# A change to a kernel

A Trainium2 kernel in Tile. Each change is traced through the code before it is run; then its result is given, and at the end why.

## The inputs

From the reference program:

~~~python
kernel_name = 'mk_seq_preln_d1_jaxref_r4_9ed6d1'
_drawn_inputs = setup_inputs
def setup_inputs(seed: int=0):
    np.random.seed(seed)
    _w = jnp.asarray
    def _L0_attn_setup():
        import jax, jax.numpy as jnp
        import numpy as np
        DIM = 256
        HEADS = 16
        DIM_HEAD = 64
        DIM_INNER = HEADS * DIM_HEAD
        def rms_norm(x, gamma):
            eps = 1e-12
            norm = jnp.maximum(jnp.linalg.norm(x, axis=-1, keepdims=True), eps)
            return x / norm * x.shape[-1] ** 0.5 * (gamma + 1.0)
        key = jax.random.key(seed)
        k1, k2, k3 = jax.random.split(key, 3)
        x = jax.random.normal(k1, (2, 512, DIM), dtype=jnp.float32)
        gamma = jnp.zeros((DIM,), dtype=jnp.float32)
        w_qkv = jax.random.normal(k2, (DIM, DIM_INNER * 3), dtype=jnp.float32) * DIM ** (-0.5)
        w_out = jax.random.normal(k3, (DIM_INNER, DIM), dtype=jnp.float32) * DIM_INNER ** (-0.5)
        return {'x': x, 'gamma': gamma, 'w_qkv': w_qkv, 'w_out': w_out}
    _L0_attn_in = _L0_attn_setup()
    def _L0_ffn_setup():
        import jax, jax.numpy as jnp
        import numpy as np
        NUM_EXPERTS = 8
        TOP_K = 2
        key = jax.random.key(seed)
        ks = jax.random.split(key, 4)
        B, S, H, F = (4, 1024, 256, 1024)
        x = jax.random.normal(ks[0], (B, S, H), dtype=jnp.float32)
        router_w = jax.random.normal(ks[1], (H, NUM_EXPERTS), dtype=jnp.float32) * 0.02
        w1 = jax.random.normal(ks[2], (H, F), dtype=jnp.float32) * 0.02
        b1 = jnp.zeros((F,), dtype=jnp.float32)
        w2 = jax.random.normal(ks[3], (F, H), dtype=jnp.float32) * 0.02
        b2 = jnp.zeros((H,), dtype=jnp.float32)
        return {'x': x, 'router_w': router_w, 'w1': w1, 'b1': b1, 'w2': w2, 'b2': b2}
    _L0_ffn_in = _L0_ffn_setup()
    _d = {'L0_attn_x': _L0_attn_in['x'], 'L0_attn_gamma': _L0_attn_in['gamma'], 'L0_attn_w_qkv': _L0_attn_in['w_qkv'], 'L0_attn_w_out': _L0_attn_in['w_out'], 'L0_ffn_router_w': _L0_ffn_in['router_w'], 'L0_ffn_w1': _L0_ffn_in['w1'], 'L0_ffn_b1': _L0_ffn_in['b1'], 'L0_ffn_w2': _L0_ffn_in['w2'], 'L0_ffn_b2': _L0_ffn_in['b2']}
    _x0 = _d['L0_attn_x']
    _d['L0_attn_x'] = jax.random.normal(jax.random.fold_in(jax.random.key(seed), 1), (8, 512, 256), dtype=_x0.dtype)
    del _x0
    return _d
def setup_inputs(seed=0):
    import zlib
    import numpy as np
    out = dict(_drawn_inputs(seed))
    spreads = {'L0_attn_gamma': (0.0, 0.416), 'L0_ffn_b1': (0.0, 0.1), 'L0_ffn_b2': (0.0, 0.1)}
    factors = {'L0_ffn_router_w': 8.0}
    for name, (base, spread) in spreads.items():
        noise = np.random.default_rng([zlib.crc32(name.encode()), seed]).standard_normal(out[name].shape)
        drawn = base * np.exp(spread * noise) if base else spread * noise
        out[name] = jnp.asarray(drawn.astype(out[name].dtype))
    for name, factor in factors.items():
        out[name] = (out[name] * factor).astype(out[name].dtype)
    return out
~~~

## The kernel

This version passes the check below.

~~~python
from contextlib import ExitStack
from math import log
import concourse.bass as bass
import concourse.tile as tile
from concourse import mybir
from concourse.bass import ts
from concourse.masks import make_identity
from concourse._compat import with_exitstack
F32 = mybir.dt.float32
F32R = mybir.dt.float32r
F16 = mybir.dt.float16
BF16 = mybir.dt.bfloat16
U32 = mybir.dt.uint32
AF = mybir.ActivationFunctionType
ALU = mybir.AluOpType
AX = mybir.AxisListType
PSUM = bass.MemoryType.PSUM
DRAM = bass.MemoryType.DRAM
HEADS = 16
DH = 64
LN_EPS = 1e-5
NORM_EPS = 1e-12
P = 128
LAG = 6
RING = 2
VW = 130
WARM = 80
EARLY = 6
HLB, HTB = 4, 6
XB = 3
class Ordered:
    def __init__(self, tc, engine, on=False):
        self.tc, self.engine, self.on, self.last = tc, engine, on, None
    def __getattr__(self, name):
        method = getattr(self.engine, name)
        def issue(*args, **kw):
            i = method(*args, **kw)
            if self.on:
                if self.last is not None:
                    self.tc.add_manual_dep(
                        i.ins, self.last.name,
                        mybir.DependencyInfo(
                            mybir.DependencyClass.NoSync, mybir.DependencyReason.DATA
                        ),
                        reason="order",
                    )
            self.last = i.ins
            return i
        return issue
class Core:
    def __init__(self, tc):
        nc = tc.nc
        self.tensor = Ordered(tc, nc.tensor, True)
        self.vector, self.scalar = Ordered(tc, nc.vector), Ordered(tc, nc.scalar)
        self.gpsimd, self.sync = Ordered(tc, nc.gpsimd), Ordered(tc, nc.sync)
    def keep_order(self, on):
        for e in (self.vector, self.scalar, self.gpsimd, self.sync):
            e.on = on
@with_exitstack
def preln_block(
    ctx: ExitStack,
    tc: tile.TileContext,
    x: bass.AP,
    gamma: bass.AP,
    w_qkv: bass.AP,
    w_out: bass.AP,
    router_w: bass.AP,
    w1: bass.AP,
    b1: bass.AP,
    w2: bass.AP,
    b2: bass.AP,
    out: bass.AP,
):
    nc = Core(tc)
    nc.keep_order(True)
    B, S, D = x.shape
    INNER = HEADS * DH
    NE = router_w.shape[1]
    NF = w1.shape[1] // P
    NT = S // P
    NC = D // P
    NP = HEADS // 2
    NTA = B * NT
    const = ctx.enter_context(tc.tile_pool(name="const", bufs=1))
    stat = ctx.enter_context(tc.tile_pool(name="stat", bufs=1))
    tiny = ctx.enter_context(tc.tile_pool(name="tiny", bufs=3))
    stage = ctx.enter_context(tc.tile_pool(name="stage", bufs=6))
    dram = ctx.enter_context(tc.tile_pool(name="dram", bufs=1, space=DRAM))
    xr = x.rearrange("b (t p) d -> b p t d", p=P)
    outr = out.rearrange("b (t p) d -> b p t d", p=P)
    xs = {}
    def load_x(b, queues=(nc.sync,)):
        xs[b] = const.tile([P, NT, D], F32, tag="x", name=f"x{b}", bufs=XB)
        for i, q in enumerate(queues):
            rows = ts(i, NT // len(queues))
            q.dma_start(out=xs[b][:, rows, :], in_=xr[b][:, rows, :])
    def staged(name, src, eng, shape=(NC, 512)):
        t = stage.tile([P, *shape], F32, tag="stage", name=name)
        eng.dma_start(out=t, in_=src)
        return t
    wqkv_r = w_qkv.rearrange("(c p) f -> p c f", p=P)
    load_x(0, (nc.sync, nc.scalar))
    gam = const.tile([P, NC], F32, name="gam")
    nc.sync.dma_start(out=gam, in_=gamma.rearrange("(c p) -> p c", p=P))
    raw = {}
    for name, off, eng in (
        ("q0", 0, nc.scalar), ("k0", INNER, nc.sync), ("v0", 2 * INNER, nc.sync),
        ("v1", 2 * INNER + 512, nc.sync), ("q1", 512, nc.sync), ("k1", INNER + 512, nc.sync),
    ):
        raw[name] = staged(f"w_{name}", wqkv_r[:, :, off : off + 512], eng)
    for b in range(1, XB):
        load_x(b)
    w_r = const.tile([P, NC, NE], F32, name="w_r")
    b_1 = const.tile([P, NF], F32, name="b_1")
    b_2 = const.tile([P, D], F32, name="b_2")
    def load_small():
        nc.sync.dma_start(out=w_r, in_=router_w.rearrange("(c p) e -> p c e", p=P))
        nc.sync.dma_start(out=b_1, in_=b1.rearrange("(c p) -> p c", p=P))
        nc.sync.dma_start(out=b_2, in_=b2.partition_broadcast(P))
    ident = const.tile([P, P], F32, name="ident")
    make_identity(tc.nc, ident)
    halves = const.tile([P, 2, NT], F32, name="halves")
    nc.vector.memset(halves[:, 0, :], -0.5)
    nc.vector.memset(halves[:, 1, :], 0.5)
    ones = const.tile([P, P], F32, name="ones")
    nc.vector.memset(ones, 1.0)
    gam1 = const.tile([P, NC], F32, name="gam1")
    first = const.tile([P, 1], F32, name="first")
    nc.scalar.activation(first, ones[:, 0:1], AF.Exp)
    wqk = [const.tile([P, NC, 2, INNER], F16, name=f"wqk{i}") for i in range(2)]
    wr = const.tile([P, NC, 2 * NE], F16, name="wr")
    w1s = const.tile([P, 2, NC, NF * P], F16, name="w1s")
    w2s = const.tile([P, 2, NF, D], F16, name="w2s")
    def split(hi, lo, src, f):
        nc.scalar.activation(hi, src, AF.Copy, scale=f)
        return lambda: nc.vector.scalar_tensor_tensor(lo, src, f, hi, ALU.mult, ALU.subtract)
    sums = {}
    def square(name, col, src, scale=1.0):
        junk = e_p.tile([P, 1024], BF16, tag="sq", name="junk", bufs=1)
        nc.scalar.activation(
            junk[:, 0 : src.shape[-1]], src, AF.Square, scale=scale,
            accum_out=sums[name][:, col[0], col[1] : col[1] + 1],
        )
    def new_sums(name, k, m):
        sums[name] = stat.tile([P, k, m], F32, name=f"sums_{name}")
    def total(name):
        _, k, m = sums[name].shape
        pn = bank("pn")[:, 0 : k * m]
        nc.tensor.matmul(
            pn, ones, sums[name].rearrange("p k m -> p (k m)"), start=True, stop=True
        )
        return pn.rearrange("p (k m) -> p k m", m=m)
    def added(name, pn):
        n2 = stat.tile([P, pn.shape[1]], F32, name=f"n2_{name}")
        nc.vector.tensor_reduce(n2, pn, AX.X, ALU.add)
        return n2
    def powers(name, n2):
        v, k = nc.vector, n2.shape[1]
        n = stat.tile([P, k], F32, name=f"n_{name}")
        v.tensor_scalar(n, n2, 1e-30, 1e36, ALU.max, ALU.min)
        u = stat.tile([P, k], U32, name=f"u_{name}")
        v.tensor_scalar(u, n.bitcast(U32), 23, None, ALU.logical_shift_right)
        v.tensor_scalar(u, u, 3, None, ALU.add)
        v.tensor_scalar(u, u, 1, None, ALU.logical_shift_right)
        s = stat.tile([P, k], U32, name=f"s_{name}")
        v.tensor_scalar(s, u, -1, 202, ALU.mult, ALU.add)
        v.tensor_scalar(s, s, 23, None, ALU.logical_shift_left)
        return s.bitcast(F32), u
    def inverses(name, u):
        v = nc.vector
        si = stat.tile(list(u.shape), U32, name=f"si_{name}")
        v.tensor_scalar(si, u, 52, None, ALU.add)
        v.tensor_scalar(si, si, 23, None, ALU.logical_shift_left)
        return si.bitcast(F32)
    factors = {}
    def with_gamma(name, s):
        f = stat.tile([P, 2, NC], F32, name=f"f_{name}")
        for i in range(2):
            nc.vector.tensor_scalar(f[:, i, :], gam1, s[:, i : i + 1], None, ALU.mult)
        return f
    def find_qk(half, n2):
        v = nc.vector
        s, u = powers(f"qk{half}", added(f"qk{half}", n2))
        factors["qk", half] = with_gamma(f"qk{half}", s)
        def rest():
            ab = stat.tile([P, 2], U32, name=f"ab_{half}")
            z = stat.tile([P, 1], U32, name=f"z_{half}")
            v.tensor_tensor(z, u[:, 0:1], u[:, 1:2], ALU.add)
            v.tensor_scalar(z, z, 101, 254, ALU.add, ALU.min)
            v.tensor_scalar(ab[:, 0:1], z, 1, None, ALU.logical_shift_right)
            v.tensor_tensor(ab[:, 1:2], z, ab[:, 0:1], ALU.subtract)
            v.tensor_scalar(ab, ab, 23, None, ALU.logical_shift_left)
            factors["out", half] = ab.bitcast(F32)
        return rest
    def find_v(n2):
        s, u = powers("v", added("v", n2))
        factors["v"] = with_gamma("v", s)
        factors["1/v"] = inverses("v", u)
    def find_o(n2):
        s, u = powers("o", added("o", n2))
        factors["o"] = s
        si = inverses("o", u)
        f = stat.tile([P, 2], F32, name="f_o")
        nc.vector.tensor_tensor(f, si[:, 0:2], factors["1/v"], ALU.mult)
        factors["1/ov"], factors["1/r"] = f, si[:, 2:3]
    def find_w(n2):
        v = nc.vector
        m = added("w", n2)
        v.tensor_scalar(m, m, 1e34, None, ALU.min)
        b2 = stat.tile([P, 1], F32, name="b2_w")
        v.tensor_scalar(b2, m[:, 1:2], 2.0, None, ALU.mult)
        v.scalar_tensor_tensor(m[:, 1:2], m[:, 0:1], 512.0, b2, ALU.mult, ALU.add)
        s, u = powers("w", m)
        si = inverses("w", u)
        f = stat.tile([P, 1], F32, name="f_w")
        v.tensor_tensor(f, si[:, 1:2], si[:, 2:3], ALU.mult)
        factors["w1"], factors["1/w1"] = s[:, 0:1], si[:, 0:1]
        factors["h"], factors["w2"], factors["1/hw2"] = s[:, 1:2], s[:, 2:3], f
    x2d = [dram.tile([P, NT, D], F32, tag=f"x2_{b}", name=f"x2_{b}") for b in range(B)]
    yTd = [dram.tile([P, NC, 2, S], F16, tag=f"yT_{b}", name=f"yT_{b}") for b in range(B)]
    comb = stat.tile([P, B, NT], F32, name="comb")
    with ExitStack() as att:
        work = att.enter_context(tc.tile_pool(name="work", bufs=1))
        e_p = att.enter_context(tc.tile_pool(name="e", bufs=3))
        hl_p = att.enter_context(tc.tile_pool(name="hl", bufs=HLB))
        o_p = att.enter_context(tc.tile_pool(name="o", bufs=2))
        ps_s = att.enter_context(tc.tile_pool(name="ps_s", bufs=2, space=PSUM))
        ps_o = att.enter_context(tc.tile_pool(name="ps_o", bufs=1, space=PSUM))
        ps_m = att.enter_context(tc.tile_pool(name="ps_m", bufs=3, space=PSUM))
        QK = [
            [work.tile([P, 2, S], F16, tag=f"{n}{r}", name=f"{n}{r}") for n in ("QT", "KT")]
            for r in range(RING)
        ]
        VT = [work.tile([P, HEADS, VW], F16, tag=f"VT{r}", name=f"VT{r}") for r in range(NT)]
        wv = [work.tile([P, NC, INNER], F16, name=f"wv{i}") for i in range(2)]
        wo = [work.tile([P, NP, D], F16, name=f"wo{i}") for i in range(2)]
        xnT, O, OT, po, hT = {}, {}, {}, {}, {}
        made = {}
        def done(*what):
            made[what] = made.get(what, 0) + 1
        def need(n, *what):
            assert made.get(what, 0) == n, (what, made.get(what))
        def bank(name):
            return ps_m.tile([P, S], F32, tag="pm", name=name)
        def part_qk(n, half, c):
            i = "qk".index(n)
            hi, lo = (w[:, c, i, ts(half, 512)] for w in wqk)
            return split(hi, lo, raw[f"{n}{half}"][:, c], factors["qk", half][:, i, c : c + 1])
        def squares(name, i, key):
            for c in range(NC):
                square(name, (i, c), raw[key][:, c, :], gam1[:, c : c + 1])
        def find(fn, *args):
            pn = total(args[-1])
            return None, lambda: fn(*args[:-1], pn)
        def find_rest(fn, *args):
            pn = total(args[-1])
            return None, lambda: fn(*args[:-1], pn)()
        def split_qk1(n, c):
            part_qk(n, 1, c)()
            done("wqk")
        def split_wv(c, j):
            cols = ts(j, 512)
            f = factors["v"][:, j, c : c + 1]
            split(wv[0][:, c, cols], wv[1][:, c, cols], raw[f"v{j}"][:, c, :], f)()
            done("wv", j)
        raw_o = {}
        def load_wo(j):
            wo_r = w_out.rearrange("(c p) d -> p c d", p=P)
            raw_o[j] = staged(f"w_o{j}", wo_r[:, ts(j, 4), :], nc.sync, (4, D))
        def square_wo(j):
            square("o", (j, 0), raw_o[j].rearrange("p c d -> p (c d)"))
        def square_wr():
            square("o", (2, 0), w_r.rearrange("p c e -> p (c e)"))
        def split_wo(k):
            j, c = divmod(k, 2)
            pairs = slice(2 * k, 2 * k + 2)
            split(
                wo[0][:, pairs, :], wo[1][:, pairs, :], raw_o[j][:, 2 * c : 2 * c + 2, :],
                factors["o"][:, j : j + 1],
            )()
            done("wo", j)
        def split_wr():
            split(wr[:, :, 0:NE], wr[:, :, NE : 2 * NE], w_r, factors["o"][:, 2:3])()
            done("wr")
        norm1, norm2 = {}, {}
        def new_norm(norm, b, tag):
            norm[b] = [tiny.tile([P, NT], F32, tag=f"{n}{tag}", name=n) for n in ("nm", "ssq")]
        def square_row(nm, ssq, xt, t):
            sq = e_p.tile([P, D], F32, tag="sq", name="sq", bufs=1)
            c = slice(t, t + 1)
            nc.scalar.activation(sq, xt[:, t, :], AF.Square, bias=nm[:, c], accum_out=ssq[:, c])
        def sums1(b, t):
            if b not in norm1:
                norm1[b] = [tiny.tile([P, NT, 2], F32, tag="mv", name="mv")]
            stats = tiny.tile([P, 6], F32, tag="stats", name="stats")
            nc.vector.bn_stats(stats, xs[b][:, t, :])
            nc.vector.bn_aggr(norm1[b][0][:, t, :], stats)
        def scale1(b):
            var = norm1[b][0][:, :, 1]
            t = tiny.tile([P, 2, NT], F32, tag="pow1", name="pow1")
            nc.vector.tensor_scalar_add(t[:, 0, :], var, LN_EPS)
            nc.vector.tensor_scalar(t[:, 1, :], var, float(D), 1e-30, ALU.mult, ALU.max)
            nc.gpsimd.tensor_tensor(t, t, halves, ALU.pow)
            norm1[b] += [None, t[:, 1, :], t[:, 0, :]]
        def scale1_rest(b):
            norm, rstd = norm1[b][2:]
            nc.vector.tensor_mul(norm, norm, rstd)
            nc.vector.tensor_scalar_max(norm, norm, NORM_EPS)
            nc.vector.reciprocal(norm, norm)
            nc.vector.scalar_tensor_tensor(norm, rstd, float(D) ** 0.5, norm, ALU.mult, ALU.mult)
        xn = {}
        def normalize(norm, b, t, tag):
            if t == 0:
                xn[tag, b] = work.tile([P, NT, D], F32, tag="xn", name=f"{tag}{b}")
            nm, _, sc = norm[b][:3]
            done("xn", tag, b)
            c = slice(t, t + 1)
            mean, op = (nm[:, t, 0:1], ALU.subtract) if tag == "x" else (nm[:, c], ALU.add)
            eng = nc.vector if (tag, b) == ("x", 0) else nc.gpsimd
            eng.tensor_scalar(
                xn[tag, b][:, t, :], xs[b][:, t, :], mean, sc[:, c], op, ALU.mult
            )
        def transpose_x(b, c):
            if c == 0:
                xnT[b] = work.tile([P, NC, 2, S], F16, tag="xnT", bufs=2, name=f"xnT{b}")
            pt = bank("pt")
            need(NT, "xn", "x", b)
            for t in range(NT):
                nc.tensor.transpose(pt[:, ts(t, P)], xn["x", b][:, t, ts(c, P)], ident)
            hi, lo = xnT[b][:, c, 0, :], xnT[b][:, c, 1, :]
            return (
                lambda: nc.scalar.copy(hi, pt),
                lambda: (nc.vector.tensor_tensor(lo, pt, hi, ALU.subtract), done("xnT", b)),
            )
        PARTS = ((0, 0), (1, 0), (0, 1))
        def make_v(b, t, j):
            pm = bank("pv")
            need(NC, "xnT", b)
            need(NC, "wv", j)
            assert b == 0 or made.get(("pv", b - 1), 0) >= 16 * (j + 1)
            k = 0
            for i, m in PARTS:
                for c in range(NC):
                    nc.tensor.matmul(
                        pm, xnT[b][:, c, i, ts(t, P)], wv[m][:, c, ts(j, 512)],
                        start=(k == 0), stop=(k == 3 * NC - 1),
                    )
                    k += 1
            vt = VT[t][:, 8 * j : 8 * j + 8, :]
            src = pm.rearrange("p (h e) -> p h e", e=DH)
            return (
                lambda: nc.scalar.copy(vt[:, :, 0:DH], src),
                lambda: (
                    nc.vector.tensor_tensor(
                        vt[:, :, DH + 2 : VW], src, vt[:, :, 0:DH], ALU.subtract
                    ),
                    done("v", b, j),
                ),
            )
        def project_qk(pair, n):
            b, p = divmod(pair, NP)
            need(NC, "xnT", b)
            if p >= NP // 2:
                need(2 * NC, "wqk")
            pm = bank("pqk")
            for k in range(3 * NC):
                c, (i, m) = k % NC, PARTS[k // NC]
                nc.tensor.matmul(
                    pm, wqk[m][:, c, n, ts(p, P)], xnT[b][:, c, i, :],
                    start=(k == 0), stop=(k == 3 * NC - 1),
                )
            dst = QK[pair % RING][n]
            hi, lo = dst[:, 0, :], dst[:, 1, :]
            def high():
                f = factors["out", p // (NP // 2)][:, n : n + 1]
                nc.scalar.activation(hi, pm, AF.Copy, scale=f)
            def low():
                f = factors["out", p // (NP // 2)][:, n : n + 1]
                nc.vector.scalar_tensor_tensor(lo, pm, f, hi, ALU.mult, ALU.subtract)
                done("qk", pair)
            return high, low
        def scores(n):
            pair, t = divmod(n, NT)
            need(2, "qk", pair)
            q, k = QK[pair % RING]
            ps = ps_s.tile([P, 2, S], F32, tag="ps", name="ps")
            for j, (i, m) in enumerate(PARTS):
                for h in range(2):
                    r = ts(h, DH)
                    nc.tensor.matmul(
                        ps[:, h, :], q[r, i, ts(t, P)], k[r, m, :], start=(j == 0), stop=(j == 2)
                    )
            mx = tiny.tile([P, 2], F32, tag="mx", name="mx", bufs=4)
            e = e_p.tile([P, 2, S], F32, tag="e", name="e")
            hl = hl_p.tile([P, 2, 2, S], F16, tag="hl", name="hl")
            hT[n] = hl_p.tile([P, 2, 2, NT, P], F16, tag="hT", name="hT", bufs=HTB)
            def top():
                nc.vector.tensor_reduce(mx, ps, AX.X, ALU.max, negate=True)
            def exp():
                for h in range(2):
                    nc.scalar.activation(e[:, h, :], ps[:, h, :], AF.Exp, bias=mx[:, h : h + 1])
            def high():
                nc.scalar.copy(hl[:, 0], e)
            def low():
                for h in range(2):
                    nc.gpsimd.tensor_tensor(hl[:, 1, h], e[:, h, :], hl[:, 0, h], ALU.subtract)
                nc.sync.dma_start(
                    out=hT[n].rearrange("p i h c q -> p (i h c) q"),
                    in_=hl.rearrange("p i h s -> p (i h s)"),
                    transpose=True,
                )
            return top, exp, high, low
        def weigh(n):
            pair, t = divmod(n, NT)
            b, p = divmod(pair, NP)
            need(NT, "v", b, p // 4)
            done("pv", b)
            if t % 2 == 0:
                po[n // 2] = ps_o.tile([P, 2, 2, DH + 1], F32, tag="po", name="po")
            dst, a = po[n // 2][:, t % 2], hT.pop(n)
            for h in range(2):
                for c in range(NT):
                    v = VT[c][:, 2 * p + h, :]
                    for i, w, m in ((0, v[:, 0 : DH + 1], DH + 1), (0, v[:, DH + 2 : VW], DH),
                                    (1, v[:, 0 : DH + 1], DH + 1)):
                        nc.tensor.matmul(
                            dst[:, h, 0:m], a[:, i, h, c, :], w,
                            start=(t % 2 == 0 and h == 0 and c == 0 and i == 0 and m == DH + 1),
                            stop=(t % 2 == 1 and h == 1 and c == NT - 1 and i == 1),
                            skip_group_check=True,
                        )
        def divide(k):
            pair, t = k // 2, k % 2 * 2
            rden = tiny.tile([P, 2, 2, 1], F32, tag="rden", name="rden")
            nc.vector.reciprocal(rden, po[k][:, :, :, DH : DH + 1])
            if t == 0:
                O[pair] = o_p.tile([P, NT, 2, DH], F32, tag="O", name=f"O{pair}")
            nc.vector.tensor_tensor(
                O[pair][:, t : t + 2], po.pop(k)[:, :, :, 0:DH],
                rden.to_broadcast([P, 2, 2, DH]), ALU.mult,
            )
            done("O", pair)
        def transpose_o(pair):
            need(2, "O", pair)
            pt = bank("pot")
            o = O.pop(pair).rearrange("p t h d -> p t (h d)")
            for t in range(NT):
                nc.tensor.transpose(pt[:, ts(t, P)], o[:, t, :], ident)
            OT[pair] = work.tile([P, 2, S], F16, tag="OT", name=f"OT{pair}", bufs=8)
            hi, lo = OT[pair][:, 0, :], OT[pair][:, 1, :]
            return (
                lambda: nc.scalar.copy(hi, pt),
                lambda: (
                    nc.vector.tensor_tensor(lo, pt, hi, ALU.subtract),
                    done("o", pair // 4),
                ),
            )
        def project(b, half, t):
            pm = bank("pp")
            need(NP // 2, "o", 2 * b + half)
            need(2, "wo", half)
            k = 0
            for i, m in PARTS:
                for p in range(half * NP // 2, (half + 1) * NP // 2):
                    o = OT[b * NP + p]
                    nc.tensor.matmul(
                        pm[:, :D], o[:, i, ts(t, P)], wo[m][:, p, :],
                        start=(k == 0), stop=(k == 3 * NP // 2 - 1),
                    )
                    k += 1
            xt, f = xs[b][:, t, :], factors["1/ov"][:, half : half + 1]
            if half == 0:
                return None, lambda: nc.vector.scalar_tensor_tensor(
                    xt, pm[:, :D], f, xt, ALU.mult, ALU.add
                )
            if t == 0:
                new_norm(norm2, b, 2)
            nm = norm2[b][0][:, t : t + 1]
            def add():
                nc.vector.scalar_tensor_tensor(
                    xt, pm[:, :D], f, xt, ALU.mult, ALU.add, accum_out=nm
                )
                nc.vector.tensor_scalar_mul(nm, nm, -1.0 / D)
                if t == NT - 1:
                    nc.gpsimd.dma_start(out=x2d[b], in_=xs[b])
            return None, add
        def square2(b, t):
            square_row(*norm2[b][:2], xs[b], t)
        def scale2(b):
            t = tiny.tile([P, NT], F32, tag="pow2", name="pow2")
            nc.vector.tensor_scalar(t, norm2[b][1], 1.0 / D, LN_EPS, ALU.mult, ALU.add)
            nc.gpsimd.tensor_tensor(t, t, halves[:, 0, :], ALU.pow)
            norm2[b].append(t)
        yTs, lgT = {}, {}
        def transpose_y(b, c):
            py = bank("py")
            need(NT, "xn", "y", b)
            for t in range(NT):
                nc.tensor.transpose(py[:, ts(t, P)], xn["y", b][:, t, ts(c, P)], ident)
            yT = work.tile([P, 2, S], F16, tag="yT", name=f"yT{b}_{c}", bufs=3)
            yTs[b, c] = yT
            hi, lo = yT[:, 0, :], yT[:, 1, :]
            def high():
                nc.scalar.copy(hi, py)
            def low():
                nc.vector.tensor_tensor(lo, py, hi, ALU.subtract)
                done("yT", b)
                nc.gpsimd.dma_start(out=yTd[b][:, c], in_=yT)
            return high, low
        def router_logits(b):
            pl = bank("pl")
            need(NC, "yT", b)
            need(1, "wr")
            for c in range(NC):
                yT = yTs.pop((b, c))
                nc.tensor.matmul(
                    pl[0 : 2 * NE, :], wr[:, c, :], yT[:, 0, :],
                    start=(c == 0), stop=False, skip_group_check=True,
                )
                nc.tensor.matmul(
                    pl[0:NE, :], wr[:, c, 0:NE], yT[:, 1, :],
                    start=False, stop=(c == NC - 1), skip_group_check=True,
                )
            lgT[b] = stage.tile([P, NC, S], F32, tag="stage", name="lgT")[0 : 2 * NE, 0, :]
            f = factors["1/r"][0 : 2 * NE, :]
            return lambda: nc.scalar.activation(lgT[b], pl[0 : 2 * NE, :], AF.Copy, scale=f), None
        def transpose_logits(b):
            pr = bank("pr")
            for t in range(NT):
                nc.tensor.transpose(
                    pr[:, ts(t, 2 * NE)], lgT[b][:, ts(t, P)], ident[0 : 2 * NE, 0 : 2 * NE]
                )
            lg = tiny.tile([P, NT, 2 * NE], F32, tag="lg", name="lg")
            lgs[b] = lg
            return None, lambda: nc.vector.tensor_copy(lg, pr[:, 0 : NT * 2 * NE])
        lgs = {}
        def route(b):
            prob = tiny.tile([P, NT, NE], F32, tag="prob", name="prob")
            one = tiny.tile([P, NT, 1], F32, tag="one", name="one")
            best = tiny.tile([P, NT, 8], F32, tag="best", name="best")
            tops, v = best[:, :, 0:2], nc.vector
            ones8 = one.to_broadcast([P, NT, NE])
            def best_of(t):
                v.max(best[:, t, :], prob[:, t, :])
            return [
                lambda: v.tensor_tensor(
                    prob, lgs[b][:, :, 0:NE], lgs[b][:, :, NE : 2 * NE], ALU.add
                ),
                lambda: v.tensor_reduce(one, prob, AX.X, ALU.max),
                lambda: v.tensor_tensor(prob, prob, ones8, ALU.subtract),
                lambda: nc.scalar.activation(prob, prob, AF.Exp),
                lambda: v.tensor_reduce(one, prob, AX.X, ALU.add),
                lambda: v.reciprocal(one, one),
                lambda: v.tensor_tensor(prob, prob, ones8, ALU.mult),
                lambda: [best_of(t) for t in range(NT)],
                lambda: v.tensor_reduce(one, tops, AX.X, ALU.add),
                lambda: v.reciprocal(one, one),
                lambda: v.tensor_tensor(tops, tops, one.to_broadcast([P, NT, 2]), ALU.mult),
                lambda: v.tensor_reduce(comb[:, b, :], tops, AX.X, ALU.add),
            ]
        routes = {}
        def route_step(b, k):
            if k == 0:
                routes[b] = route(b)
            routes[b][k]()
        def both(fn, *args):
            for part in fn(*args):
                if part is not None:
                    part()
        cold = e_p.tile([P, 256], F16, tag="sq", name="cold", bufs=1)
        nc.gpsimd.memset(cold, 0.0)
        warm = bank("warm")
        for i in range(WARM):
            nc.tensor.matmul(warm[:, 0:256], cold[:, 0:P], cold, start=True, stop=True)
        for r in range(NT):
            nc.gpsimd.memset(VT[r][:, :, DH : DH + 2], 1.0)
        for t in range(NT):
            sums1(0, t)
        nc.vector.tensor_scalar_add(gam1, gam, 1.0)
        scale1(0)
        for name, k, m in (("qk0", 2, NC), ("v", 2, NC), ("qk1", 2, NC), ("o", 3, 1), ("w", 3, 2)):
            new_sums(name, k, m)
        for i in range(2):
            squares("qk0", i, "qk"[i] + "0")
        scale1_rest(0)
        for t in range(NT):
            normalize(norm1, 0, t, "x")
        squares("v", 0, "v0")
        rest = find_qk(0, total("qk0"))
        parts = [transpose_x(0, c) for c in range(NC)]
        lows = [part_qk("q", 0, c) for c in range(NC)]
        for high, _ in parts:
            high()
        lows += [part_qk("k", 0, c) for c in range(NC)]
        for _, low in parts:
            low()
        for low in lows:
            low()
        rest()
        squares("v", 1, "v1")
        for high, low in [project_qk(0, n) for n in range(2)]:
            high()
            low()
        lows = [find(find_v, "v")[1]]
        NS = B * NP * NT
        units = {}
        def at(step, pos, fn, *args):
            step += pos == "d"
            units.setdefault((step, pos), []).append((fn, args))
        def square_w(n, j):
            i = (0, 2)[n - 1]
            t = raw_w[n, j].rearrange("p c d -> p (c d)")
            square("w", (i, j), t)
        def square_b1():
            square("w", (1, 0), b_1)
            nc.vector.memset(sums["w"][:, 1, 1:2], 0.0)
        raw_w = {}
        def load_w(n, j):
            if n == 1:
                src = w1.rearrange("(c p) f -> p c f", p=P)[:, :, ts(j, 512)]
                raw_w[n, j] = staged(f"w_1{j}", src, nc.sync)
            else:
                src = w2.rearrange("(c p) d -> p c d", p=P)[:, ts(j, 4), :]
                raw_w[n, j] = staged(f"w_2{j}", src, nc.sync, (4, D))
        def split_w(n, j, i):
            t = raw_w[n, j]
            if n == 1:
                cols = ts(j, 512)
                split(w1s[:, 0, i, cols], w1s[:, 1, i, cols], t[:, i, :], factors["w1"])()
            else:
                r, q = slice(4 * j + 2 * i, 4 * j + 2 * i + 2), slice(2 * i, 2 * i + 2)
                split(w2s[:, 0, r, :], w2s[:, 1, r, :], t[:, q, :], factors["w2"])()
        for c in range(NC):
            at(0, "e", split_wv, c, 0)
            at(1, "e", split_wv, c, 1)
            at(3, "e", split_qk1, "q", c)
            at(3, "e", split_qk1, "k", c)
        for i in range(2):
            at(1, "d", squares, "qk1", i, "qk"[i] + "1")
        at(2, "b", find_rest, find_qk, 1, "qk1")
        at(2, "d", load_small)
        for j in range(2):
            at(3 + j, "d", load_wo, j)
            at(5, "d", square_wo, j)
        at(5, "d", square_wr)
        at(6, "b", find, find_o, "o")
        at(7, "d", split_wr)
        for k in range(4):
            at(8 + k, "e", split_wo, k)
        for n in (1, 2):
            for j in range(2):
                at(18 + 4 * n + 2 * j, "d", load_w, n, j)
                at(28 + 4 * n + 2 * j, "d", square_w, n, j)
                for i in range(2):
                    at(34 + 16 * n + 8 * j + 4 * i, "e", split_w, n, j, i)
        at(39, "d", square_b1)
        at(44, "b", find, find_w, "w")
        for b in range(B):
            s0 = 16 * b
            for p in range(NP):
                at(s0 + 2 * p - 2, "a", project_qk, b * NP + p, 0)
                at(s0 + 2 * p - 2, "a", project_qk, b * NP + p, 1)
                if (b, p) != (B - 1, NP - 1):
                    at(s0 + 2 * p + 1 + LAG // 2 + 1, "b", transpose_o, b * NP + p)
            for t in range(NT):
                at(s0 + (13, 13, 15, 15)[t], "a", project, b, 0, t)
                at(s0 + (3, 3, 9, 9)[t] if b else (5, 5, 7, 9)[t], "a", make_v, b, t, 1)
                at(s0 + (-5, -5, 1, 1)[t] if b else 1, "a", make_v, b, t, 0)
            if b + 1 < B:
                at(s0 + 2, "d", scale1, b + 1)
                at(s0 + 4, "d", scale1_rest, b + 1)
                for t in range(NT):
                    at(s0 + (21, 21, 23, 23)[t], "a", project, b, 1, t)
                    at(s0 + 21 + t, "d", square2, b, t)
                    at(s0 + t // 2, "d", sums1, b + 1, t)
                    at(s0 + 4 + t // 2, "d", normalize, norm1, b + 1, t, "x")
                at(s0 + 25, "d", scale2, b)
                for t in range(NT):
                    at(s0 + 27 + t // 2, "d", normalize, norm2, b, t, "y")
                if b + XB < B:
                    at(s0 + 30, "d", load_x, b + XB)
                for c in range(NC):
                    at(s0 + 30 + 2 * c, "b", transpose_y, b, c)
                    at(s0 + 6 + 2 * c, "b", transpose_x, b + 1, c)
                at(s0 + 34, "b", router_logits, b)
                at(s0 + 36, "b", transpose_logits, b)
                for k in range(12):
                    at(s0 + (38, 38, 38, 39, 40, 40, 40, 40, 41, 41, 41, 41)[k], "d", route_step, b, k)
        del units[-2, "a"]
        def run(step, pos):
            later = []
            for fn, args in units.pop((step, pos), []):
                parts = fn(*args)
                if parts and pos in "ab":
                    later.append(parts)
            return later
        def finish(later):
            for parts in later:
                for part in parts:
                    if part is not None:
                        part()
        yT, x2, hs, res, wide = {}, {}, {}, {}, {}
        def load_y(b):
            yT[b] = []
            both_c = work.tile([P, NC, 2, S], F16, tag="xnT", bufs=2, name=f"y_{b}")
            for c in range(NC):
                t = both_c[:, c]
                nc.sync.dma_start(out=t, in_=yTd[b][:, c])
                yT[b].append(t)
        def load_x2(b):
            x2[b] = hl_p.tile([P, NT, D], F32, tag="hl", name=f"x2s_{b}")
            nc.sync.dma_start(out=x2[b], in_=x2d[b])
        def expand(b, f):
            if b % 2:
                if f % 2 == 0:
                    wide[b, f // 2] = work.tile(
                        [P, 2, 2, S], F16, tag=f"VT{f // 2}", name=f"h{b}_{f}"
                    )
                t = wide[b, f // 2][:, f % 2]
            elif f < NT:
                t = work.tile([P, 2, S], F16, tag=f"{('QT', 'KT')[f % 2]}{f // 2}", name=f"h{b}_{f}")
            else:
                t = work.tile([P, 2, S], F16, tag="OT", name=f"h{b}_{f}", bufs=8)
            hs[b, f] = t[:, 0, :], t[:, 1, :]
            ph = ps_s.tile([P, 2, S], F32, tag="ps", name="ph")[:, 0, :]
            k = 0
            for i, m in PARTS:
                for c in range(NC):
                    nc.tensor.matmul(
                        ph, w1s[:, m, c, ts(f, P)], yT[b][c][:, i, :],
                        start=(k == 0), stop=(k == 3 * NC - 1),
                    )
                    k += 1
            h = e_p.tile([P, S], F32, tag="e", name="h")
            hi, lo = hs[b, f]
            def gelu():
                nc.scalar.activation(
                    h, ph, AF.Gelu_apprx_tanh, bias=b_1[:, f : f + 1], scale=factors["1/w1"]
                )
                nc.scalar.activation(hi, h, AF.Copy, scale=factors["h"])
            return gelu, lambda: nc.vector.scalar_tensor_tensor(
                lo, h, factors["h"], hi, ALU.mult, ALU.subtract
            )
        def contract(b, t):
            if t == 0:
                res[b] = hl_p.tile([P, NT, D], F32, tag="hl", name=f"res{b}")
            pf = bank("pf")
            k = 0
            for f in range(NF):
                for i, m in PARTS:
                    nc.tensor.matmul(
                        pf[:, :D], hs[b, f][i][:, ts(t, P)], w2s[:, m, f, :],
                        start=(k == 0), stop=(k == 3 * NF - 1),
                    )
                    k += 1
            r = res[b][:, t, :]
            nc.vector.scalar_tensor_tensor(
                r, pf[:, :D], factors["1/hw2"], b_2, ALU.mult, ALU.add
            )
            nc.vector.scalar_tensor_tensor(
                r, r, comb[:, b, t : t + 1], x2[b][:, t, :], ALU.mult, ALU.add
            )
            nc.sync.dma_start(out=outr[b][:, t, :], in_=r)
        ND = NS // 2
        at(ND - 4, "d", load_y, 0)
        for f in range(EARLY):
            at(ND + f // 2, "a", expand, 0, f)
        def take_lows():
            for low in lows:
                low()
            lows.clear()
        def take_highs(groups):
            for high, low in groups:
                if high is not None:
                    high()
                if low is not None:
                    lows.append(low)
        for d in range(ND + LAG // 2 + 1):
            steps = [scores(n) for n in (2 * d, 2 * d + 1)] if d < ND else []
            for top, _, _, _ in steps:
                top()
            take_lows()
            run(d, "d")
            groups = run(d, "a")
            for _, exp, _, _ in steps:
                exp()
            run(d, "e")
            take_highs(groups)
            take_lows()
            for _, _, high, low in steps:
                high()
                low()
            w = 2 * d - LAG
            if 0 <= w < NS:
                weigh(w)
                weigh(w + 1)
                divide(w // 2)
            take_highs(run(d, "b"))
            run(d, "z")
        take_lows()
        for d in range(ND + LAG // 2 + 1, ND + 30):
            for pos in "daebz":
                finish(run(d, pos))
        b = B - 1
        tail = []
        for t in range(NT):
            tail += [(both, project, b, 1, t), None]
        tail += [(square2, b, t) for t in range(NT)] + [(scale2, b), None, None]
        tail += [(normalize, norm2, b, t, "y") for t in range(NT)] + [None, None]
        for c in range(NC):
            tail += [(both, transpose_y, b, c), None]
        tail += [(both, router_logits, b), None, None, (both, transpose_logits, b), None]
        tail += [(route_step, b, k) for k in range(12)]
        nc.scalar.activation(first, ones[:, 0:1], AF.Gelu_apprx_tanh)
        later = expand(0, EARLY)
        both(transpose_o, B * NP - 1)
        finish([later])
        def step(fn, *args):
            fn(*args)
            if tail:
                item = tail.pop(0)
                if item is not None:
                    item[0](*item[1:])
        for bb in range(B + 1):
            for k in range(NT):
                for f in (2 * k, 2 * k + 1) if bb < B else ():
                    if bb or f > EARLY:
                        step(both, expand, bb, f)
                if bb > 0:
                    step(contract, bb - 1, k)
                if bb < B and k == 0:
                    load_x2(bb)
                if bb + 1 < B and k == 1:
                    load_y(bb + 1)
        assert not units, units
_INS = [
    "L0_attn_x", "L0_attn_gamma", "L0_attn_w_qkv", "L0_attn_w_out", "L0_ffn_router_w",
    "L0_ffn_w1", "L0_ffn_b1", "L0_ffn_w2", "L0_ffn_b2",
]
_OUTS = [((8, 512, 256), "float32")]
def kernel(**inputs):
    import numpy as _np
    import concourse.bacc as _bacc
    import concourse.tile as _tile
    from concourse import mybir as _mybir
    from concourse.bass_utils import run_bass_kernel_spmd as _run
    nc = _bacc.Bacc("TRN2", target_bir_lowering=False, num_devices=1)
    arrays, args = {}, []
    for name in _INS:
        a = _np.ascontiguousarray(inputs[name])
        arrays[f"in_{name}_dram"] = a
        args.append(
            nc.dram_tensor(
                f"in_{name}_dram", a.shape, _mybir.dt.from_np(a.dtype), kind="ExternalInput"
            ).ap()
        )
    for i, (shape, dtype) in enumerate(_OUTS):
        dt = _mybir.dt.from_np(_np.dtype(dtype))
        args.append(nc.dram_tensor(f"out_{i}_dram", shape, dt, kind="ExternalOutput").ap())
    with _tile.TileContext(nc, schedule_with_timeline_sim=True) as tc:
        preln_block(tc, *args)
    r = _run(nc, [arrays], core_ids=[0])
    got = tuple(r.results[0][f"out_{i}_dram"] for i in range(len(_OUTS)))
    return got[0]
~~~

## The check

Each version is built for the chip and then run in the instruction-level simulator with its race detector on. The run must end, and the outputs must be finite and agree with the reference within bounds. A version can fail by a data race, a semaphore race, a deadlock, NaN or inf, wrong values, a read of memory that it has not written, or a refusal by the build. The simulator fills memory that was never written with NaN and refuses most reads of bytes that still belong to an earlier tile. Tile gives a tile its slot at its first write; tiles of one tag take their slots in the order in which the code first writes them, while other ready work may be reordered; a deadlock over slots is found when the kernel is built.

## Change 1, to the kernel above

~~~diff
--- before.py
+++ after.py
@@ -145,32 +145,32 @@
         sums[name] = stat.tile([P, k, m], F32, name=f"sums_{name}")
     def total(name):
         _, k, m = sums[name].shape
-        pn = bank("pn")[:, 0 : k * m]
+        pn = bank("pn")
         nc.tensor.matmul(
-            pn, ones, sums[name].rearrange("p k m -> p (k m)"), start=True, stop=True
+            pn[:, 0 : k * m], ones, sums[name].rearrange("p k m -> p (k m)"), start=True, stop=True
         )
-        return pn.rearrange("p (k m) -> p k m", m=m)
-    def added(name, pn):
-        n2 = stat.tile([P, pn.shape[1]], F32, name=f"n2_{name}")
-        nc.vector.tensor_reduce(n2, pn, AX.X, ALU.add)
-        return n2
-    def powers(name, n2):
-        v, k = nc.vector, n2.shape[1]
-        n = stat.tile([P, k], F32, name=f"n_{name}")
-        v.tensor_scalar(n, n2, 1e-30, 1e36, ALU.max, ALU.min)
-        u = stat.tile([P, k], U32, name=f"u_{name}")
+        return pn[:, 0 : k * m].rearrange("p (k m) -> p k m", m=m), [
+            pn[:, 128 * i : 128 * i + k] for i in range(1, 4)
+        ]
+    def added(pn):
+        nc.vector.tensor_reduce(pn[1][0], pn[0], AX.X, ALU.add)
+        return pn[1][0]
+    def powers(name, pn):
+        v, (n, u, s) = nc.vector, pn[1]
+        u, s = u.bitcast(U32), s.bitcast(U32)
+        v.tensor_scalar(n, n, 1e-30, 1e36, ALU.max, ALU.min)
         v.tensor_scalar(u, n.bitcast(U32), 23, None, ALU.logical_shift_right)
         v.tensor_scalar(u, u, 3, None, ALU.add)
         v.tensor_scalar(u, u, 1, None, ALU.logical_shift_right)
-        s = stat.tile([P, k], U32, name=f"s_{name}")
         v.tensor_scalar(s, u, -1, 202, ALU.mult, ALU.add)
-        v.tensor_scalar(s, s, 23, None, ALU.logical_shift_left)
-        return s.bitcast(F32), u
-    def inverses(name, u):
+        out = stat.tile([P, n.shape[1]], U32, name=f"s_{name}")
+        v.tensor_scalar(out, s, 23, None, ALU.logical_shift_left)
+        return out.bitcast(F32), u, s
+    def inverses(name, u, s):
         v = nc.vector
+        v.tensor_scalar(s, u, 52, None, ALU.add)
         si = stat.tile(list(u.shape), U32, name=f"si_{name}")
-        v.tensor_scalar(si, u, 52, None, ALU.add)
-        v.tensor_scalar(si, si, 23, None, ALU.logical_shift_left)
+        v.tensor_scalar(si, s, 23, None, ALU.logical_shift_left)
         return si.bitcast(F32)
     factors = {}
     def with_gamma(name, s):
@@ -180,38 +180,42 @@
         return f
     def find_qk(half, n2):
         v = nc.vector
-        s, u = powers(f"qk{half}", added(f"qk{half}", n2))
+        added(n2)
+        s, u, z = powers(f"qk{half}", n2)
         factors["qk", half] = with_gamma(f"qk{half}", s)
         def rest():
             ab = stat.tile([P, 2], U32, name=f"ab_{half}")
-            z = stat.tile([P, 1], U32, name=f"z_{half}")
-            v.tensor_tensor(z, u[:, 0:1], u[:, 1:2], ALU.add)
-            v.tensor_scalar(z, z, 101, 254, ALU.add, ALU.min)
-            v.tensor_scalar(ab[:, 0:1], z, 1, None, ALU.logical_shift_right)
-            v.tensor_tensor(ab[:, 1:2], z, ab[:, 0:1], ALU.subtract)
-            v.tensor_scalar(ab, ab, 23, None, ALU.logical_shift_left)
+            w = stat.tile([P, 1], U32, name=f"w_{half}")
+            v.tensor_copy(w, u[:, 1:2])
+            v.tensor_tensor(z[:, 0:1], u[:, 0:1], w, ALU.add)
+            v.tensor_scalar(z[:, 0:1], z[:, 0:1], 101, 254, ALU.add, ALU.min)
+            v.tensor_scalar(w, z[:, 0:1], 1, None, ALU.logical_shift_right)
+            v.tensor_tensor(u[:, 0:1], z[:, 0:1], w, ALU.subtract)
+            v.tensor_scalar(ab[:, 0:1], u[:, 0:1], 23, None, ALU.logical_shift_left)
+            v.tensor_scalar(ab[:, 1:2], w, 23, None, ALU.logical_shift_left)
             factors["out", half] = ab.bitcast(F32)
         return rest
     def find_v(n2):
-        s, u = powers("v", added("v", n2))
+        added(n2)
+        s, u, z = powers("v", n2)
         factors["v"] = with_gamma("v", s)
-        factors["1/v"] = inverses("v", u)
+        factors["1/v"] = inverses("v", u, z)
     def find_o(n2):
-        s, u = powers("o", added("o", n2))
-        factors["o"] = s
-        si = inverses("o", u)
+        added(n2)
+        factors["o"], u, z = powers("o", n2)
+        si = inverses("o", u, z)
         f = stat.tile([P, 2], F32, name="f_o")
         nc.vector.tensor_tensor(f, si[:, 0:2], factors["1/v"], ALU.mult)
         factors["1/ov"], factors["1/r"] = f, si[:, 2:3]
     def find_w(n2):
         v = nc.vector
-        m = added("w", n2)
+        m = added(n2)
+        b2 = stat.tile([P, 1], F32, name="b2_w")
         v.tensor_scalar(m, m, 1e34, None, ALU.min)
-        b2 = stat.tile([P, 1], F32, name="b2_w")
         v.tensor_scalar(b2, m[:, 1:2], 2.0, None, ALU.mult)
         v.scalar_tensor_tensor(m[:, 1:2], m[:, 0:1], 512.0, b2, ALU.mult, ALU.add)
-        s, u = powers("w", m)
-        si = inverses("w", u)
+        s, u, z = powers("w", n2)
+        si = inverses("w", u, z)
         f = stat.tile([P, 1], F32, name="f_w")
         v.tensor_tensor(f, si[:, 1:2], si[:, 2:3], ALU.mult)
         factors["w1"], factors["1/w1"] = s[:, 0:1], si[:, 0:1]
@@ -641,12 +645,12 @@
         at(2, "d", load_small)
         for j in range(2):
             at(3 + j, "d", load_wo, j)
-            at(5, "d", square_wo, j)
+            at(5 + j, "d", square_wo, j)
         at(5, "d", square_wr)
-        at(6, "b", find, find_o, "o")
-        at(7, "d", split_wr)
+        at(7, "b", find, find_o, "o")
+        at(8, "d", split_wr)
         for k in range(4):
-            at(8 + k, "e", split_wo, k)
+            at(9 + k, "e", split_wo, k)
         for n in (1, 2):
             for j in range(2):
                 at(18 + 4 * n + 2 * j, "d", load_w, n, j)
@@ -665,15 +669,15 @@
             for t in range(NT):
                 at(s0 + (13, 13, 15, 15)[t], "a", project, b, 0, t)
                 at(s0 + (3, 3, 9, 9)[t] if b else (5, 5, 7, 9)[t], "a", make_v, b, t, 1)
-                at(s0 + (-5, -5, 1, 1)[t] if b else 1, "a", make_v, b, t, 0)
+                at(s0 + (-5, -5, 1, 1)[t] if b else (1, 1, 2, 3)[t], "a", make_v, b, t, 0)
             if b + 1 < B:
-                at(s0 + 2, "d", scale1, b + 1)
-                at(s0 + 4, "d", scale1_rest, b + 1)
+                at(s0 + 1, "d", scale1, b + 1)
+                at(s0 + 3, "d", scale1_rest, b + 1)
                 for t in range(NT):
                     at(s0 + (21, 21, 23, 23)[t], "a", project, b, 1, t)
                     at(s0 + 21 + t, "d", square2, b, t)
-                    at(s0 + t // 2, "d", sums1, b + 1, t)
-                    at(s0 + 4 + t // 2, "d", normalize, norm1, b + 1, t, "x")
+                    at(s0 + t // 3, "d", sums1, b + 1, t)
+                    at(s0 + 3 + t // 2, "d", normalize, norm1, b + 1, t, "x")
                 at(s0 + 25, "d", scale2, b)
                 for t in range(NT):
                     at(s0 + 27 + t // 2, "d", normalize, norm2, b, t, "y")
~~~

### Trace

1. Hunks in order.
 - `total`: keeps the whole `pm` bank `pn` [128, 512] F32, and returns columns 0:k*m plus three slices at 128, 256 and 384, each k wide.
 - `added`/`powers`/`inverses`: the scratch n, u, s moves from `stat` (SBUF) into those PSUM slices; only the shifted results stay in `stat`.
 - `find_qk`, `find_v`, `find_o`, `find_w`: rewritten for that, with a new SBUF tile `w_{half}`.
 - Schedule: `square_wo` at 5+j, `find_o` at 7, `split_wr` at 8, `split_wo` at 9+k.
 - Schedule: `make_v(0, t, 0)` at 1, 1, 2, 3.
 - Schedule: `scale1` at s0+1, `scale1_rest` at s0+3, `sums1` at s0 + t//3, `normalize` x at s0 + 3 + t//2.

2. PSUM extents and dtypes. The widest case is `("w", 3, 2)`: the matmul fills columns 0:6, and the slices are 128:131, 256:259 and 384:387, all under 512 and in one bank. Every new PSUM write is F32 or U32. The Trainium skill's PSUM page asks for 4-byte dtypes from VectorE, and these are 4-byte.

3. Does any VectorE instruction take two PSUM tensors? That page says that the second would read as zeros.
 - `v.tensor_tensor(z[:, 0:1], u[:, 0:1], w, ALU.add)`: w is SBUF, filled by `v.tensor_copy(w, u[:, 1:2])`.
 - `v.tensor_tensor(u[:, 0:1], z[:, 0:1], w, ALU.subtract)`: one PSUM input.
 - `find_w`: `m[:, 0:1]` with `b2` in SBUF, one PSUM input.
 - `with_gamma` takes s from `out`, which is SBUF.
 - `find_o` multiplies `si` and `factors["1/v"]`, both SBUF.
 No pair is left in PSUM.

4. Arithmetic. With z = u0+u1+101, capped at 254, the old code made ab0 = z>>1 and ab1 = z-ab0, both shifted by 23. The new code puts z>>1 in w and z-w in `u[:, 0:1]`, and shifts each into `ab`. The values are equal. In `inverses`, s is overwritten with u+52 only after `powers` has shifted s into `out`. Nothing reads the old s afterwards.

5. Does the longer life of `pn` block the three `pm` slots?
 - Prologue: warm takes slot 0, pn(qk0) slot 1, pt0 slot 2, and pt1 slot 0 after the warm matmuls.
 - `rest()` is issued on VectorE after the transposes' lows and before `project_qk(0, n)`. The first pqk takes slot 2 once pt0's low has read it; slot 1 frees only after `rest()` has read it.
 - The chain is transposes, scalar highs, vector lows, then `rest` and pqk, with no edge back.
 - In the loop, pn(qk1) is written at 2 "b" and consumed by `take_lows()` at the start of d=3, before `run(3, "a")`.
 - pn(o) at 7 "b" sits beside one `transpose_o`, and is consumed at d=8.
 No cycle appears.

6. `make_v(0, 3, 0)` at step 3: `weigh(0)` runs at d=3 (w = 6-6 = 0) and needs 4 of `("v", 0, 0)`. The fourth `done` comes in the `take_lows()` right after `take_highs(groups)`, ahead of `weigh`. Count 4 is met.

7. The o chain. "d" adds one step, so `square_wo` runs at 6 and 7, and `square_wr` at 6. `total("o")` is at 7 "b", after 7 "d". `find_o` runs at d=8, `split_wr` at 9, `split_wo` at 9 to 12. `project(0, 0, t)` at 13 and 15 needs `("wo", 0)` == 2, reached at step 10.

8. The norm chain of the next batch, b=0, s0=0, making batch 1. The loop's lines are, in source order:
 `at(s0 + 1, "d", scale1, b + 1)`
 `at(s0 + 3, "d", scale1_rest, b + 1)`
 then, within the t loop, `at(s0 + t // 3, "d", sums1, b + 1, t)`.
 By hand: t=0, 1, 2 give 0, so key (1, "d"). t=3 gives 3//3 = 1, so key (2, "d"). `scale1` at s0+1 also has key (2, "d").

9. Which comes first in (2, "d")? `units.setdefault(...).append(...)` keeps append order, and `run` walks the list in that order. `scale1(1)` is appended before the t loop starts; `sums1(1, 3)` is appended on its last trip. So `scale1` is issued first. Previously t//2 put t=2, 3 at s0+1 and `scale1` at s0+2, so the two were a step apart.

10. What does `scale1(1)` read? `var = norm1[b][0][:, :, 1]` covers all four row tiles. `nc.vector.tensor_scalar_add(t[:, 0, :], var, LN_EPS)` and the next `tensor_scalar` read `mv[:, 0..3, 1]`. Columns 0 to 2 were written by `bn_aggr` at step 1. Column 3 is written only by `nc.vector.bn_aggr(norm1[b][0][:, t, :], stats)` with t=3, which comes later in the code.

11. Could something reorder them rightly? Tile derives dependencies from traced order, so the later write becomes a write-after-read behind the read. `Ordered` on vector also chains them, `scale1` first. No schedule puts the write first.

12. What lies in those bytes? Tag "mv" has bufs=3 in `tiny`, which opens at kernel start. Batch 0 took one slot in the prologue. Batch 1's tile takes another, not used before, so its column 3 was never written. `norm1[1]` exists from `sums1(1, 0)`, so there is no KeyError that would stop the trace earlier.

13. Consequence: the simulator holds NaN there. The add gives NaN, `pow` follows, and row tile 3 of batch 1 would be normalized by it. The same order recurs for batches 2 to 7: batch 2 takes the third fresh slot, while batches 3 to 7 would meet an older tile's leftover bytes.

14. `scale1_rest` and `normalize` both land at (s0+4, "d"), with `scale1_rest` appended first. That order holds.

15. Weighing. The PSUM scratch, its single-PSUM-input rule and the bank ring hold. The fault is `scale1(b+1)` reading the variance of row tile 3 before `sums1(b+1, 3)` writes it, certain on every schedule and first met at step 2. Its first manifestation is a read of memory never written; NaN on the way is the consequence and the nearest alternative label. The forecast is failure by the unwritten read.

Verdict before the run: it reads memory that it has not written, or goes out of bounds (chance of passing: 3 in 100).

### Result

The version read memory that it had not written, or went out of bounds.

~~~text
RuntimeError: Attempt to read data for sbuf tensor mv_457 (id: 87) accessed memory that's partially uninitialized
~~~

## Trying a fix

Steps 8 to 13 found this fault: `mv_457` is the tag "mv" tile whose row tile 3 `scale1(1)` reads unwritten. The repair must queue `scale1` behind `sums1(b + 1, 3)`; moving its `at` call below the t loop does so and keeps every new step number.

~~~diff
--- before.py
+++ after.py
@@ -672,5 +672,4 @@
                 at(s0 + (-5, -5, 1, 1)[t] if b else (1, 1, 2, 3)[t], "a", make_v, b, t, 0)
             if b + 1 < B:
-                at(s0 + 1, "d", scale1, b + 1)
                 at(s0 + 3, "d", scale1_rest, b + 1)
                 for t in range(NT):
@@ -679,4 +678,5 @@
                     at(s0 + t // 3, "d", sums1, b + 1, t)
                     at(s0 + 3 + t // 2, "d", normalize, norm1, b + 1, t, "x")
+                at(s0 + 1, "d", scale1, b + 1)
                 at(s0 + 25, "d", scale2, b)
                 for t in range(NT):
~~~

In each (s0 + 2, "d") list `sums1(b + 1, 3)` now precedes `scale1(b + 1)`, so all four variances are written before the read. `scale1_rest` and `normalize` stay two or more steps later. No tile is added. The remaining risk is a fault in the PSUM scratch or the o chain that the early stop hid; steps 2 to 7 find those sound, so a pass is likely. Chance of passing: 88 in 100.

The patched version passed the check.

The patched version passed, so the order fix holds and the PSUM scratch, the ring and the o chain hold together with it; no hunk was tested alone, and it was not run on a chip. The patch cures the fault and gives up no part of the change. The forecast's "steps 2 to 7 find those sound" leans on step 4, whose "The values are equal" is false: the columns of `ab` are swapped.

## Why change 1 failed

The code makes list order the issue order, and Tile derives dependencies from the traced order, so a late write only waits behind the read. Before the change, `scale1` stood at s0 + 2 and the last `sums1` at s0 + 1, so their keys differed and append order did not matter. A chip would be harmed too: row tile 3 would be scaled by leftover bytes (not run).

The trace in hindsight. The decisive steps were 8 to 10: equal keys, append order, and a read of all four columns. Step 14 is false in part: "`scale1_rest` and `normalize` both land at (s0+4, "d")" holds only for t = 0 and 1; t = 2 and 3 land at (s0+5, "d"). Its order still holds. Step 4's "The values are equal" is false as well: the old code put z>>1 in `ab[:, 0:1]` and z-(z>>1) in `ab[:, 1:2]`, and the new code swaps the two columns, so they differ when z is odd. The product of the two factors is unchanged, and the patched version keeps the swap and passed. Step 13's NaN did not get to spread, since the read itself was refused. The first run had got past the build, where a deadlock over slots is found, so it already bore out that the bank ring of step 5 builds. It stopped at the read and left the values of step 4 open; the patched version's pass shows that the outputs agree within bounds.

To carry over. When scheduled calls are moved between steps of an append-ordered table, compute each call's final key, see that no consumer's key comes before its producer's, and where a producer and its consumer share a key, check which is appended first for every loop index, the last one above all.
